# A change to a kernel

A Trainium2 kernel in raw Bass for eight cores. Each change is traced through the code before it is run; then its result is given, and at the end why.

## The inputs

From the reference program:

~~~python
kernel_name = 'mk_conv_preact_d2_conv_nchw384_r4_d43596'
_drawn_inputs = setup_inputs
def setup_inputs(seed: int=0):
    np.random.seed(seed)
    _w = jnp.asarray
    def _rec_inputs():
        import jax
        import jax.numpy as jnp
        _gk = jax.random.key(seed)
        x = -0.0001538 + 1 * jax.random.normal(jax.random.fold_in(_gk, 1), (16, 96, 32, 32), jnp.float32)
        return x
    x = _rec_inputs()
    def _L0_conv_setup():
        import jax, jax.numpy as jnp
        import numpy as np
        B, C, H, W = (16, 96, 32, 32)
        NUM_HEADS = 8
        HEAD_DIM = C // NUM_HEADS
        SCALE = HEAD_DIM ** (-0.5)
        key = jax.random.key(seed)
        k0, k1, k2, k3 = jax.random.split(key, 4)
        s = 0.02
        return {'x': jax.random.normal(k0, (B, C, H, W), dtype=jnp.float32), 'w_qkv': jax.random.normal(k1, (3 * C, C), dtype=jnp.float32) * s, 'w_proj': jax.random.normal(k2, (C, C), dtype=jnp.float32) * s, 'b_proj': jax.random.normal(k3, (C,), dtype=jnp.float32) * s}
    _L0_conv_all = _L0_conv_setup()
    _L0_conv_in = {k: v for k, v in _L0_conv_all.items() if k in ('w_qkv', 'w_proj', 'b_proj')}
    del _L0_conv_all
    def _L1_conv_setup():
        import jax, jax.numpy as jnp
        import numpy as np
        B, C, H, W = (32, 96, 28, 28)
        E, HID, K = (4, 96, 2)
        key = jax.random.key(seed)
        ks = jax.random.split(key, 5)
        x = jax.random.normal(ks[0], (B, C, H, W), jnp.float32)
        gate_w = jax.random.normal(ks[1], (C, E), jnp.float32) * 0.02
        gate_b = jnp.zeros((E,), jnp.float32)
        w1 = jax.random.normal(ks[2], (E, HID, C), jnp.float32) * 0.02
        b1 = jnp.zeros((E, HID), jnp.float32)
        w2 = jax.random.normal(ks[3], (E, C, HID), jnp.float32) * 0.02
        b2 = jnp.zeros((E, C), jnp.float32)
        return {'x': x, 'gate_w': gate_w, 'gate_b': gate_b, 'w1': w1, 'b1': b1, 'w2': w2, 'b2': b2}
    _L1_conv_all = _L1_conv_setup()
    _L1_conv_in = {k: v for k, v in _L1_conv_all.items() if k in ('gate_w', 'gate_b', 'w1', 'b1', 'w2', 'b2')}
    del _L1_conv_all
    return {'x': x, 'L0_conv_w_qkv': _L0_conv_in['w_qkv'], 'L0_conv_w_proj': _L0_conv_in['w_proj'], 'L0_conv_b_proj': _L0_conv_in['b_proj'], 'L1_conv_gate_w': _L1_conv_in['gate_w'], 'L1_conv_gate_b': _L1_conv_in['gate_b'], 'L1_conv_w1': _L1_conv_in['w1'], 'L1_conv_b1': _L1_conv_in['b1'], 'L1_conv_w2': _L1_conv_in['w2'], 'L1_conv_b2': _L1_conv_in['b2']}
def setup_inputs(seed=0):
    import zlib
    import numpy as np
    out = dict(_drawn_inputs(seed))
    spreads = {'L1_conv_gate_b': (0.0, 0.8), 'L1_conv_b1': (0.0, 0.324), 'L1_conv_b2': (0.0, 0.1)}
    factors = {'L0_conv_w_qkv': 8.0,
     'L0_conv_w_proj': 8.0,
     'L0_conv_b_proj': 3.049,
     'L1_conv_gate_w': 8.0}
    for name, (base, spread) in spreads.items():
        noise = np.random.default_rng([zlib.crc32(name.encode()), seed]).standard_normal(out[name].shape)
        drawn = base * np.exp(spread * noise) if base else spread * noise
        out[name] = jnp.asarray(drawn.astype(out[name].dtype))
    for name, factor in factors.items():
        out[name] = (out[name] * factor).astype(out[name].dtype)
    return out
~~~

## The kernel

This version passes the check below. Parts that the changes do not touch are left out, as marked.

~~~python
import struct
from contextlib import ExitStack
import concourse.bass as bass
from concourse import mybir
ALU = mybir.AluOpType
ACT = mybir.ActivationFunctionType
AX = mybir.AxisListType
F32 = mybir.dt.float32
BF16 = mybir.dt.bfloat16
I32 = mybir.dt.int32
CORES = 8
B, C, H, W = 16, 96, 32, 32
OWN = B // CORES
OTHERS = B - OWN
PASSES = OTHERS // OWN
N = H * W
NH, D = 8, 12
HG = 4
UNITS = NH // HG
GROUP = D * HG
SCALE = float(D) ** -0.5
P = 128
HALF = 512
HALVES = N // HALF
KT = N // P
QT = HALF // P
PARTS = 3
PAIRS = PARTS * PARTS * D
ROWS = PAIRS + PARTS
ONES0 = 96
VW = 32
LW = VW // UNITS
DW = NH * HALF // P
E, HID, K = 4, 96, 2
BLK = E * HID // P
SHARE = P // E
TWO_ONES = struct.unpack("f", struct.pack("I", 0x3F803F80))[0]
GRP = 3
# ... lines 39 to 44 stand in the diff
ALL = OWN * STEPS
UNIT = KT
NUNITS = ALL // UNIT
# ... lines 48 to 60 stand in the diff
def steps_end(m):
# ... lines 62 to 80 stand in the diff
NORM = STATS + 2
GATE = ALL + 1
# ... lines 83 to 87 left out
Y_BANKS = (MXB, MXB + 1, MXB + 2, ACC, MXB)
# ... lines 89 to 91 left out
def redo(b, what, half=None):
    return REDO * b + what if half is None else REDO * b + REDO_HALF + 6 * half + what
def misc_jobs(mixing):
    at = {}
    def put(slot, *job):
        at.setdefault(slot, []).append(job)
    for r in range(OWN):
        put(FIRST_MEANS + 2 * r, "mean", r)
        put(FIRST_MEANS + 2 * r + 1, "dev", r)
# ... lines 101 to 108 stand in the diff
    put(NORM + 2, "dev", OWN)
    put(GATE, "gate", 0)
    if mixing:
        for i, slot in enumerate(HIDDEN_SLOTS):
# ... lines 113 to 122 left out
        for half in range(HALVES):
# ... lines 124 to 127 left out
def wait(eng, sem, value):
    if value > 0:
        eng.wait_ge(sem, value)
def search_place(t, i):
    _, tile, tiles, first = MAXIMA[share(t)]
    h, r = divmod(HG * (t - first) + i, tiles * HALVES)
    return h, tile + r // HALVES, r % HALVES
def attention_mixture_kernel(nc, x, x_rest, wqk, wv, wp, gw, gb, w1, b1, w2, b2, b2_tiles, ident, gavg, spread_den,
                             one_row, expert_rows, out):
    with ExitStack() as ctx:
        def sb(name, shape, dt=F32):
            return ctx.enter_context(nc.sbuf_tensor(name, shape, dt))
        def fixed(name):
            return ctx.enter_context(nc.semaphore(name))
        pass_sems = []
        def sem(name):
            pass_sems.append(fixed(name))
            return pass_sems[-1]
        ps = ctx.enter_context(nc.psum_tensor("ps", [P, 8, HALF], F32))
        X = sb("X", [C, OWN, N])
        xn = sb("xn", [C, OWN, N])
        Qs = sb("Qs", [P, OWN, HALVES, UNITS, HG, HALF], BF16)
        Ks = sb("Ks", [P, OWN, UNITS, HG, N], BF16)
        V = [sb(f"V{i}", [P, KT, NH, VW]) for i in range(OWN)]
        qkf = sb("qkf", [C, 2, N])
        rest = qkf[:].rearrange("c w (i n) -> c (w i) n", n=HALF)
        parts_all = sb("parts_all", [P, 2, PARTS, N], BF16)
        parts = parts_all[0:C]
        probs = sb("probs", [P, 2, HG, HALF])
        acc_sb = [sb(f"acc_sb{i}", [P, HALF]) for i in range(HALVES)]
        den = [sb(f"den{i}", [P, HALF]) for i in range(HALVES)]
        lc = [sb(f"lc{i}", [P, DW]) for i in range(HALVES)]
# ... lines 160 to 165 stand in the diff
        mts = sb("mts", [MR, P])
        mparts = sb("mparts", [MR, PARTS, P], BF16)
        identity = sb("identity", [P, P])
        gavg_sb = sb("gavg_sb", [C, C])
        wqk_sb = sb("wqk_sb", [C, 2, C])
# ... lines 171 to 181 left out
        ones = sb("ones", [P, P])
        warm = sb("warm", [P, P + HALF], BF16)
        tables = sb("tables", [P, 2])
# ... lines 185 to 187 left out
        dev, var, sd, nt, sc, bi = (sb(n, [C, ROUNDS]) for n in ("dev", "var", "sd", "nt", "sc", "bi"))
# ... lines 189 to 192 left out
        scale = sb("scale", [P, OWN, KT])
# ... lines 194 to 206 left out
        coef = [sb(f"coef{k}", [P, E, KT]) for k in range(K)]
# ... lines 208 to 219 stand in the diff
        arrived = fixed("arrived")
        go = {n: fixed(f"go_{n}") for n in ("pe", "act", "dve", "pool")}
        queued, shifted = fixed("queued"), sem("shifted")
        saved, more_in, redone, stored_again = fixed("saved"), fixed("more_in"), fixed("redone"), fixed("stored_again")
        x_in = [[sem(f"x_in{b}{i}") for i in range(HALVES)] for b in range(OWN)]
# ... lines 225 to 239 stand in the diff
        mparts_ready = sem("mparts_ready")
        mrow_in = [sem(f"mrow_in{i}") for i in range(2)]
        st_ready, exp_done, pv_done, acc_out = sem("st_ready"), sem("exp_done"), sem("pv_done"), sem("acc_out")
        lc_in, rl_ready, r_out, l_in = sem("lc_in"), sem("rl_ready"), sem("r_out"), sem("l_in")
        den_ready, on_ready = sem("den_ready"), sem("on_ready")
        first_spread, first_spread_out = sem("first_spread"), sem("first_spread_out")
        h_xn, e_in, e_out = sem("h_xn"), sem("e_in"), sem("e_out")
        scale_ready, cnt_in = sem("scale_ready"), sem("cnt_in")
        hid_ready, hid_out = sem("hid_ready"), sem("hid_out")
# ... lines 249 to 293 stand in the diff
                for k in range(PARTS):
                    sp.wait_ge(mparts_ready, PARTS * m + k + 1)
                    sp.dma_start(Qs[PAIRS + k:PAIRS + k + 1, b, half, g, :, tile * P:(tile + tiles) * P],
                                 mparts[0:HG * tiles, k, :]).then_inc(mrow_in[m % 2], 16)
            def collect_den(hh):
                half = hh % HALVES
                sp.wait_ge(acc_out, hh + 1)
                sp.dma_start(lc[half][:], acc_sb[half][D:P:LW, :]).then_inc(lc_in, 16)
            def spread_den_rows(hh):
                half = hh % HALVES
                sp.wait_ge(rl_ready, hh + 1)
                sp.dma_start(r_dram[half].rearrange("h (c w) -> (h c) w", w=DW), lc[half][:]).then_inc(r_out, 16)
# ... lines 306 to 341 stand in the diff
                todo[3 * UNIT + 1] = [(load_image_parts, 1)]
                for slot in sorted(todo):
# ... lines 344 to 378 stand in the diff
            run_pass()
            results = [(b, i, slice(i * HALF, (i + 1) * HALF)) for b in range(OWN) for i in range(HALVES)]
# ... lines 381 to 415 left out
        def _(pe):
            def run_pass(mixing):
                jobs, number = misc_jobs(mixing)
                def turn(*job):
# ... lines 420 to 426 stand in the diff
                def dev_(r):
                    pe.wait_ge(gn_in, 2 * r + 2)
                    turn("dev", r)
                    pe.matmul(ps[0:C, MISC, 0:1], gavg_sb[:], dev[:, r:r + 1],
                              start=True, stop=True).then_inc(misc_ready, 1)
# ... lines 432 to 442 stand in the diff
                    turn("v", b, i)
                    n = KT // 2
                    for k in range(n):
                        kt = i * n + k
                        mm = pe.matmul(ps[:, MISC, k * C:(k + 1) * C], xn[:, b, kt * P:(kt + 1) * P], wv_sb[:],
                                       start=True, stop=True)
                    mm.then_inc(misc_ready, 1)
# ... lines 450 to 457 stand in the diff
                    pe.wait_ge(negm_ready, m + 1)
                    turn("max", m)
                    pe.transpose(ps[0:rows, MISC, 0:P], negm[m % 2][:, 0:rows], identity[:]).then_inc(misc_ready, 1)
# ... lines 461 to 532 left out
                def do_jobs(slot):
                    for job in jobs.get(slot, ()):
                        does[job[0]](*job[1:])
                def score_t(a, j):
                    m = share(a)
                    u, tile, tiles, first = MAXIMA[m]
                    b, half, g = unit(u)
                    queries = tiles * P
# ... lines 541 to 546 stand in the diff
                        pe.wait_ge(exp_done, score + 1)
                    elif searched is not None:
                        pe.wait_ge(max_done, searched + 1)
                    for n in range(QT // tiles):
                        kt = (a - first) * (QT // tiles) + n
                        mm = pe.matmul(ps[:, bank, n * queries:(n + 1) * queries],
                                       Ks[0:ROWS, b, g, j, kt * P:(kt + 1) * P],
                                       Qs[0:ROWS, b, half, g, j, tile * P:tile * P + queries], start=True, stop=True)
                    mm.then_inc(st_ready, 1)
                def score_m(t, i):
# ... lines 557 to 568 stand in the diff
                              start=True, stop=True).then_inc(mx_ready, 1)
                def prob_v(a, part):
                    u, tile, tiles, first = MAXIMA[share(a)]
# ... lines 572 to 574 left out
                    todo = {1: (0,), 2: (1,), 3: (2, 3)}[part] if several == QT else (0,) if part == (2 if a < LATE // HG else 3) else ()
# ... lines 576 to 584 left out
                    for n in todo:
                        kt = (a - first) * several + n
                        for j in range(HG):
                            mm = pe.matmul(ps[VW * j:VW * (j + 1), ACC, tile * P:tile * P + queries],
                                           V[b][:, kt, HG * g + j, :], probs[:, a % 2, j, n * queries:(n + 1) * queries],
# ... lines 590 to 611 stand in the diff
                    for j in range(HG):
                        if a is not None:
# ... lines 614 to 616 left out
                        if a and j:
# ... lines 618 to 625 stand in the diff
                done, spreads = 0, 0
# ... lines 627 to 691 left out
        def _(act):
            def run_pass(mixing):
# ... lines 694 to 699 left out
                def v(b, i):
# ... lines 701 to 704 left out
                    src = ps[:, MISC, 0:n * C].rearrange("p (k h d) -> p k h d", k=n, d=D)
                    for g in range(UNITS):
                        heads = slice(HG * g, HG * (g + 1))
                        ins = nc.scalar.copy(V[b][:, i * n:(i + 1) * n, heads, LW * g:LW * g + D], src[:, :, heads, :])
                    ins.then_inc(misc_out, 1)
# ... lines 710 to 718 stand in the diff
                    left("max", m)
                    wait(act, mparts_ready, PARTS * m)
                    nc.scalar.copy(mts[0:rows], ps[0:rows, MISC, 0:P]).then_inc(misc_out, 1)
# ... lines 722 to 728 left out
                def do_jobs(slot):
                    for job in jobs.get(slot, ()):
                        if job[0] in does:
                            does[job[0]](*job[1:])
# ... lines 733 to 738 left out
                def copy_acc(hh):
                    act.wait_ge(pv_done, HSTEPS * (hh + 1))
                    wait(act, on_ready, hh - 1)
                    nc.scalar.copy(acc_sb[hh % HALVES][:], ps[:, ACC, :]).then_inc(acc_out, 1)
                deviation(0)
                def first_mid_part(i):
# ... lines 745 to 769 stand in the diff
                        if j == 2:
# ... lines 771 to 778 stand in the diff
                        weight_exp(0)
# ... lines 780 to 786 left out
                if mixing:
# ... lines 788 to 796 left out
                    for slot in range(SLOTS + 5, SLOTS + 8):
# ... lines 798 to 803 stand in the diff
            act.wait_ge(flags_ready, 1)
            done = act.value_load(complete[0:1, 0:1], min_val=0, max_val=1)
            with act.If(done == 0):
# ... lines 807 to 811 left out
                for b in range(OWN):
                    act.wait_ge(redone, redo(b, REDO_COPY))
                    nc.scalar.copy(coef_t[:], ps[0:E * KT, MISC, 0:P]).then_inc(redone, 1)
                    for half in range(HALVES):
                        cols = slice(half * HALF, (half + 1) * HALF)
# ... lines 817 to 822 left out
        def _(dve):
            def over_e(v):
                return v.unsqueeze(2).broadcast_to([P, KT, E])
            def run_pass(mixing):
# ... lines 827 to 862 left out
                def seed(r):
# ... lines 864 to 867 left out
                    nc.vector.tensor_scalar(sc[:, it].bitcast(I32), sc[:, it].bitcast(I32), -1, GUESS,
                                            ALU.mult, ALU.add).then_inc(newton_in, 1)
                def normalise(r, half):
                    cols = slice(half * HALF, (half + 1) * HALF)
                    return nc.vector.tensor_scalar(xn[:, r % OWN, cols], X[:, r % OWN, cols], sc[:, r:r + 1],
                                                   bi[:, r:r + 1], ALU.mult, ALU.add)
# ... lines 874 to 888 stand in the diff
                    left("proj", hh)
                    nc.vector.tensor_tensor(X[:, b, cols], ps[0:C, MISC, :], X[:, b, cols], ALU.add).then_inc(misc_out, 1)
# ... lines 891 to 972 left out
                def do_jobs(slot):
                    for job in jobs.get(slot, ()):
                        if job[0] in does:
                            does[job[0]](*job[1:])
# ... lines 977 to 982 left out
                image_stats(0)
# ... lines 984 to 1012 stand in the diff
                                negm[m % 2][:, 0:HG * tiles].rearrange("p (h t) -> p h t", h=HG),
                                hm[u % 2][:, :, tile:tile + tiles, :], AX.X, ALU.max, negate=True).then_inc(negm_ready, 1)
# ... lines 1015 to 1101 left out
        def _(pool):
            def run_pass(mixing):
# ... lines 1104 to 1131 left out
                def split_max(m):
                    rows = HG * MAXIMA[m][2]
                    pool.wait_ge(misc_out, number["max", m] + 1)
                    if m:
                        pool.wait_ge(mrow_in[(m - 1) % 2], 16 * PARTS * ((m - 1) // 2 + 1))
                    split([mparts[0:rows, i, :] for i in range(PARTS)], mts[0:rows], max_parts)
                def split_qk(which):
# ... lines 1139 to 1149 stand in the diff
                    pool.wait_ge(l_in, 16 * (hh + 1))
                    if hh >= HALVES:
                        pool.wait_ge(misc_ready, number["proj", hh - HALVES] + 1)
                    nc.gpsimd.tensor_tensor(on[half][:], acc_sb[half][:], den[half][:], ALU.mult).then_inc(on_ready, 1)
                todo = {}
                for m in range(len(MAXIMA)):
# ... lines 1156 to 1165 stand in the diff
                todo[UNIT + 2] = [(split_qk, 0)]
# ... lines 1167 to 1170 left out
                if mixing:
                    for half in range(HALVES):
                        cols = slice(half * HALF, (half + 1) * HALF)
                        pool.wait_ge(y_out, half + 1)
# ... lines 1175 to 1180 stand in the diff
                for g in range(UNITS):
                    ins = nc.gpsimd.memset(V[i][:, :, HG * g:HG * (g + 1), LW * g + D:LW * g + D + 1], 1.0)
                ins.then_inc(set_up, 1)
            nc.gpsimd.memset(ones[:], 1.0).then_inc(set_up, 1)
# ... lines 1185 to 1202 left out
    wqk = np.stack([w[i].reshape(UNITS, HG, D, C).transpose(3, 0, 2, 1).reshape(C, C) for i in range(2)], axis=1)
# ... lines 1204 to 1231 left out
    for core in range(CORES):
# ... lines 1233 to 1241 left out
~~~

## The check

Each version is built for the chip and then run in the instruction-level simulator with its race detector on. The run must end, and the outputs must be finite and agree with the reference within bounds. A version can fail by a data race, a semaphore race, a deadlock, NaN or inf, wrong values, a read of memory that it has not written, or a refusal by the build. The simulator fills memory that was never written with NaN and refuses most reads of bytes that still belong to an earlier tile.

## Change 1, to the kernel above

~~~diff
--- before.py
+++ after.py
@@ -39,6 +39,7 @@
 EPS = 1e-5
 DURING_SEARCH = OWN
 GUESS = 0x5F3759DF
+LEAST = -3.0e38
 NEWTON_STEPS = 3
 ROUNDS = 2 * OWN
 STEPS = KT * UNITS * HALVES
@@ -48,13 +49,14 @@
 HSTEPS = UNITS * KT
 LEAD = 11
 SLOTS = ALL + LEAD
-START = 5
-FIRST_SHARES = (1,) * QT
-MAXIMA = tuple((0, sum(FIRST_SHARES[:i]), n, sum(FIRST_SHARES[:i]) * UNIT // QT)
-               for i, n in enumerate(FIRST_SHARES)) + tuple((u, 0, QT, UNIT * u) for u in range(1, NUNITS))
+SHARED = HG * QT
+MAXIMA = tuple((u, 0, QT, UNIT * u) for u in range(NUNITS))
 SC, MXB, ACC, MISC = 0, 3, 6, 7
 ROT = 3
-FIRST_BANKS = (SC, SC + 1, SC + 2, ACC)
+PAD_BANKS = (SC, SC + 1, SC + 2)
+PIECE_BANKS = (MXB + 2, ACC, ACC, ACC)
+SECOND_BANKS = (SC, SC + 1, SC + 2, ACC)
+SECOND = {UNIT: (0,), UNIT + 1: (1,), UNIT + 2: (2, 3)}
 FIRST_MEANS = -5
 def share(t):
     return max(m for m, (_, _, _, first) in enumerate(MAXIMA) if first <= t)
@@ -62,19 +64,19 @@
     _, _, tiles, first = MAXIMA[m]
     return first + tiles * UNIT // QT
 def attended(slot):
-    if slot >= UNIT + LEAD:
-        return slot - LEAD
-    return {START + a * (UNIT + LEAD - START) // UNIT: a for a in range(UNIT)}.get(slot)
+    return slot - LEAD if slot >= LEAD else None
+def searched(t):
+    return SHARED + HG * (t - UNIT)
 LATE = HG * (ALL - LEAD)
-LATE_RING = (SC, SC + 1, SC + 2, MXB + 1, MXB + 2, MXB)
+LATE_RING = (SC, SC + 1, SC + 2, MXB, MXB + 1, MXB + 2)
 SCORE_BANKS = [SC + i % ROT for i in range(LATE)] + [
     LATE_RING[(LATE % ROT + n) % len(LATE_RING)] for n in range(HG * LEAD)]
 def tile_before(i):
     before = [n for n in range(i) if SCORE_BANKS[n] == SCORE_BANKS[i]]
     if before:
         return before[-1], None
-    searched = [m for m in range(HG * ALL) if MXB + m % ROT == SCORE_BANKS[i]]
-    return None, searched[-1] if searched else None
+    last = [m for m in range(searched(ALL)) if MXB + m % ROT == SCORE_BANKS[i]]
+    return None, last[-1] if last else None
 def acc_slot(hh):
     return LEAD + HSTEPS * (hh + 1)
 STATS = acc_slot(1) + 13
@@ -101,8 +103,8 @@
     for m in range(len(MAXIMA)):
         put(steps_end(m), "max", m)
     for i in range(2):
-        put(i - 1, "v", 0, i)
-        put(START + 1 + 3 * i, "v", 1, i)
+        put(UNIT - 2 + i, "v", 0, i)
+        put(UNIT + 1 + i, "v", 1, i)
     for hh in range(OWN * HALVES - 1):
         put(acc_slot(hh) + 8, "proj", hh)
     put(NORM, "mean", OWN)
@@ -160,6 +162,8 @@
         den_t = sb("den_t", [P, QT * NH])
         den_rows = sb("den_rows", [P, QT * P])
         on = [sb(f"on{i}", [P, HALF]) for i in range(HALVES)]
+        q0, k1, kd = on[0], den[0], den[1]
+        raise_by = probs[:].rearrange("p t h n -> p (t h) n")
         MR = HG * QT
         hm = [sb(f"hm{i}", [P, HG, QT, HALVES]) for i in range(2)]
         negm = [sb(f"negm{i}", [P, MR]) for i in range(2)]
@@ -208,12 +212,12 @@
         coef_t = sb("coef_t", [E * KT, P])
         expert_sb = sb("expert_sb", [E * KT, KT, P])
         b2_tiles_sb = sb("b2_tiles_sb", [E * KT, KT, C])
-        q_dram = nc.dram_tensor("q_scratch", (OWN, HALVES, UNITS, PARTS * D, HG * HALF), BF16).ap()
-        k_dram = nc.dram_tensor("k_scratch", (OWN, UNITS, PARTS * D, HG * N), BF16).ap()
+        q_dram = nc.dram_tensor("q_scratch", (OWN, HALVES, PARTS, UNITS, D, HG * HALF), BF16).ap()
+        k_dram = nc.dram_tensor("k_scratch", (OWN, PARTS, UNITS, D, HG * N), BF16).ap()
         r_dram = nc.dram_tensor("r_scratch", (HALVES, NH, HALF), F32).ap()
         queue = nc.dram_tensor("queue", (OTHERS, C, N), F32).ap()
         queue_next = nc.dram_tensor("queue_next", (OTHERS - OWN, C, N), F32).ap()
-        w_first, w_in = [fixed(f"w_first{i}") for i in range(2)], fixed("w_in")
+        w_mean, w_qk, w_in = fixed("w_mean"), fixed("w_qk"), fixed("w_in")
         key_ones, v_zero, set_up, chain_s = fixed("key_ones"), fixed("v_zero"), fixed("set_up"), fixed("chain_s")
         warm_set, flags_ready = fixed("warm_set"), fixed("flags_ready")
         stored = fixed("stored")
@@ -225,15 +229,15 @@
         chain_v, chain_p = sem("chain_v"), sem("chain_p")
         gn_in, gn_sd, gn_out = sem("gn_in"), sem("gn_sd"), sem("gn_out")
         newton_in, newton_out = sem("newton_in"), sem("newton_out")
-        xn_first, xn_ready = sem("xn_first"), sem("xn_ready")
-        first_mm, first_hi, first_rest, first_mid, first_parts = (
-            sem("first_mm"), sem("first_hi"), sem("first_rest"), sem("first_mid"), sem("first_parts"))
-        first_parts_v = sem("first_parts_v")
+        xn_first, xn_ready = [sem(f"xn_first{i}") for i in range(HALVES)], sem("xn_ready")
+        pad_mm, q0_ready, k1_ready, kd_ready = sem("pad_mm"), sem("q0_ready"), sem("k1_ready"), sem("kd_ready")
+        differ, raised_by = sem("differ"), sem("raised_by")
+        first_mm, first_hi, first_rest = sem("first_mm"), sem("first_hi"), sem("first_rest")
+        first_mid, first_mid_p, first_parts = sem("first_mid"), sem("first_mid_p"), sem("first_parts")
         second_mm, second_out, parts_ready = sem("second_mm"), sem("second_out"), sem("parts_ready")
-        k_out = [[sem(f"k_out{b}{g}") for g in range(UNITS)] for b in range(OWN)]
-        q_out = [[[sem(f"q_out{b}{i}{g}") for g in range(UNITS)] for i in range(HALVES)] for b in range(OWN)]
+        k_out = [[sem(f"k_out{b}{k}") for k in range(PARTS)] for b in range(OWN)]
+        q_out = [[sem(f"q_out{b}{i}") for i in range(HALVES)] for b in range(OWN)]
         k_in = [[sem(f"k_in{b}{g}") for g in range(UNITS)] for b in range(OWN)]
-        qk_more = sem("qk_more")
         q_in = [[[sem(f"q_in{b}{i}{g}") for g in range(UNITS)] for i in range(HALVES)] for b in range(OWN)]
         misc_ready, misc_out = sem("misc_ready"), sem("misc_out")
         mx_ready, max_done, negm_ready = sem("mx_ready"), sem("max_done"), sem("negm_ready")
@@ -249,45 +253,37 @@
         y_ready, y_out = sem("y_ready"), sem("y_out")
         res_ready = [sem(f"res_ready{b}") for b in range(OWN)]
         PIECES = ((1, 0), (1, 1), (0, 0), (0, 1))
-        POOL_PIECES, DVE_PIECES = (0, 3), (1, 2)
-        WEIGHTS_FIRST = ((gavg_sb, gavg), (wqk_sb, wqk))
+        K_PIECES, Q_PIECES = (0, 1), (2, 3)
         WEIGHTS = ((wv_sb, wv), (identity, ident), (wp_sb, wp), (gw_sb, gw), (w1_sb, w1), (b1_sb, b1), (w2_sb, w2),
                    (b2_sb, b2), (spread_sb, spread_den), (one_row_sb, one_row))
         W_ALL = 16 * (len(WEIGHTS) + 1)
         WEIGHTS_MORE = ((expert_sb, expert_rows), (b2_tiles_sb, b2_tiles))
-        def k_stored(b, g):
-            return 16 * PARTS if (b, g) == (0, 0) else 16
+        def q_stored(b, half):
+            return 16 * PARTS if (b, half) == (0, 0) else 16
         def unit(u):
             b, i = divmod(u, HALVES * UNITS)
             return b, i // UNITS, i % UNITS
         block = ctx.enter_context(nc.Block())
         @block.sync
         def _(sp):
-            def store_k(b, g, ks=slice(0, PARTS)):
-                sp.dma_start(k_dram[b, g].rearrange("(k d) (h n) -> (d h) k n", d=D, n=N)[:, ks],
-                             parts[g * GROUP:(g + 1) * GROUP, 1, ks]).then_inc(k_out[b][g], 16)
-            def store_q(b, half, g, ks=range(PARTS)):
-                for k in ks:
-                    sp.dma_start(q_dram[b, half, g].rearrange("(d k) (h n) -> d k h n", k=PARTS, n=HALF)[:, k],
-                                 parts[g * GROUP:(g + 1) * GROUP, 0, k, half * HALF:(half + 1) * HALF]).then_inc(
-                                     q_out[b][half][g], 16)
-            def load_k(b, g, pair=None):
-                sp.wait_ge(k_out[b][g], k_stored(b, g))
-                heads = slice(0, HG) if pair is None else slice(2 * pair, 2 * pair + 2)
-                n = (heads.stop - heads.start) * N
-                first = heads.start * N
-                sp.dma_start(Ks[0:PAIRS, b, g, heads].rearrange("p h n -> p (h n)"),
-                             k_dram[b, g, :, first:first + n].unsqueeze(1).broadcast_to(
-                                 [PARTS * D, PARTS, n])).then_inc(qk_more if pair else k_in[b][g], 16)
-            def load_q(b, half, g, pair=None):
-                sp.wait_ge(q_out[b][half][g], 16 * PARTS)
-                heads = slice(0, HG) if pair is None else slice(2 * pair, 2 * pair + 2)
-                n = (heads.stop - heads.start) * HALF
-                first = heads.start * HALF
+            def store_k(b, k):
+                sp.dma_start(k_dram[b, k].rearrange("g d (h n) -> (g d h) n", n=N), parts[:, 1, k]).then_inc(
+                    k_out[b][k], 16)
+            def store_q_part(b, half, k):
+                sp.dma_start(q_dram[b, half, k].rearrange("g d (h n) -> (g d h) n", n=HALF),
+                             parts[:, 0, k, half * HALF:(half + 1) * HALF]).then_inc(q_out[b][half], 16)
+            def store_q(b, half):
+                sp.dma_start(q_dram[b, half].rearrange("k g d (h n) -> (g d h) k n", n=HALF),
+                             parts[:, 0, :, half * HALF:(half + 1) * HALF]).then_inc(q_out[b][half], 16)
+            def load_k(b, g, k):
+                sp.wait_ge(k_out[b][k], 16)
+                sp.dma_start(Ks[k * PARTS * D:(k + 1) * PARTS * D, b, g].rearrange("p h n -> p (h n)"),
+                             k_dram[b, k, g].unsqueeze(1).broadcast_to([D, PARTS, HG * N])).then_inc(k_in[b][g], 16)
+            def load_q(b, half, g):
+                sp.wait_ge(q_out[b][half], q_stored(b, half))
                 for c in range(PARTS):
-                    sp.dma_start(Qs[c * PARTS * D:(c + 1) * PARTS * D, b, half, g, heads].rearrange("p h n -> p (h n)"),
-                                 q_dram[b, half, g, :, first:first + n]).then_inc(
-                                     qk_more if pair else q_in[b][half][g], 16)
+                    sp.dma_start(Qs[c * PARTS * D:(c + 1) * PARTS * D, b, half, g].rearrange("p h n -> p (h n)"),
+                                 q_dram[b, half, :, g].rearrange("k d n -> d k n")).then_inc(q_in[b][half][g], 16)
             def place_max(m):
                 u, tile, tiles, _ = MAXIMA[m]
                 b, half, g = unit(u)
@@ -306,36 +302,32 @@
                 sp.wait_ge(r_out, 16 * (hh + 1))
                 sp.dma_start(den[half][:], r_dram[half].unsqueeze(1).broadcast_to([NH, LW, HALF])).then_inc(l_in, 16)
             def run_pass():
-                sp.wait_ge(first_hi, 2)
-                store_k(0, 0, slice(0, 1))
-                sp.wait_ge(first_hi, 3)
-                store_q(0, 0, 0, (0,))
-                sp.wait_ge(first_mid, 2)
-                store_k(0, 0, slice(1, 2))
-                sp.wait_ge(first_parts, 1)
-                sp.wait_ge(first_parts_v, 1)
-                store_k(0, 0, slice(2, 3))
-                sp.wait_ge(first_mid, 3)
-                store_q(0, 0, 0, (1,))
-                sp.wait_ge(first_parts_v, 2)
-                store_q(0, 0, 0, (2,))
+                sp.wait_ge(first_hi, len(K_PIECES))
+                store_k(0, 0)
+                sp.wait_ge(first_mid, len(K_PIECES))
+                store_k(0, 1)
+                sp.wait_ge(first_hi, len(K_PIECES) + 1)
+                store_q_part(0, 0, 0)
+                sp.wait_ge(first_parts, len(K_PIECES))
+                store_k(0, 2)
+                sp.wait_ge(first_mid_p, 1)
+                store_q_part(0, 0, 1)
                 sp.wait_ge(key_ones, 1)
-                load_k(0, 0, 0)
-                for pair in range(2):
-                    load_q(0, 0, 0, pair)
-                load_k(0, 0, 1)
-                store_k(0, 1)
-                store_q(0, 0, 1)
-                load_k(0, 1)
+                for k in range(PARTS):
+                    load_k(0, 1, k)
+                sp.wait_ge(first_parts, len(K_PIECES) + 1)
+                store_q_part(0, 0, 2)
                 load_q(0, 0, 1)
+                for k in range(PARTS):
+                    load_k(0, 0, k)
+                load_q(0, 0, 0)
                 todo = {}
                 for m in range(len(MAXIMA)):
                     todo.setdefault(steps_end(m) + 0.5, []).append((place_max, m))
                 for hh in range(OWN * HALVES - 1):
                     todo.setdefault(acc_slot(hh) + 0.6, []).append((collect_den, hh))
                     todo.setdefault(acc_slot(hh) + 3.6, []).append((spread_den_rows, hh))
-                todo[0] = [(store_half, 1)]
-                todo[0.2] = [(load_half, 1)]
+                todo[UNIT] = [(store_half, 1), (load_half, 1)]
                 todo[2 * UNIT + 1] = [(store_image, 0)]
                 todo[2 * UNIT + 2] = [(load_image_parts, 0)]
                 todo[3 * UNIT] = [(store_image, 1)]
@@ -344,35 +336,33 @@
                     for do, which in todo[slot]:
                         do(which)
             def store_half(half):
-                sp.wait_ge(first_parts, len(POOL_PIECES))
-                for g in range(UNITS):
-                    store_q(0, half, g)
+                sp.wait_ge(first_parts, len(PIECES))
+                store_q(0, half)
             def load_half(half):
                 for g in range(UNITS):
                     load_q(0, half, g)
             def store_image(qk):
                 sp.wait_ge(parts_ready, PARTS * (qk + 1))
-                for g in range(UNITS):
-                    if qk == 0:
-                        for half in range(HALVES):
-                            store_q(1, half, g)
-                    else:
-                        store_k(1, g)
+                if qk == 0:
+                    for half in range(HALVES):
+                        store_q(1, half)
+                else:
+                    for k in range(PARTS):
+                        store_k(1, k)
             def load_image_parts(qk):
                 for g in range(UNITS):
                     if qk == 0:
                         for half in range(HALVES):
                             load_q(1, half, g)
                     else:
-                        load_k(1, g)
+                        for k in range(PARTS):
+                            load_k(1, g, k)
             def load_image(b, src):
                 for half in range(HALVES):
                     cols = slice(half * HALF, (half + 1) * HALF)
                     sp.dma_start(X[:, b, cols], src[b, :, cols]).then_inc(x_in[b][half], 16)
-            load_image(0, x)
-            for i, (dst, src) in enumerate(WEIGHTS_FIRST):
-                sp.dma_start(dst[:], src).then_inc(w_first[i], 16)
-            load_image(1, x)
+            for b in range(OWN):
+                load_image(b, x)
             for dst, src in WEIGHTS:
                 sp.dma_start(dst[:], src).then_inc(w_in, 16)
             sp.dma_start(gb_sb[:], gb.partition_broadcast(P)).then_inc(w_in, 16)
@@ -420,7 +410,7 @@
                     wait(pe, misc_out, number[job])
                 def mean(r):
                     if r == 0:
-                        pe.wait_ge(w_first[0], 16)
+                        pe.wait_ge(w_mean, 16)
                     pe.wait_ge(gn_in, 2 * r + 1)
                     turn("mean", r)
                     pe.matmul(ps[0:C, MISC, 0:2], gavg_sb[:], mv[:, r], start=True, stop=True).then_inc(misc_ready, 1)
@@ -432,11 +422,35 @@
                 def keep_warm(n, bank):
                     for _ in range(n):
                         pe.matmul(ps[:, bank, :], warm[:, 0:P], warm[:, P:], start=True, stop=True)
-                def project_first(qk, half, i):
-                    pe.wait_ge(w_first[1], 16)
-                    pe.wait_ge(xn_first, half + 1)
-                    pe.matmul(ps[0:C, FIRST_BANKS[i], :], wqk_sb[:, qk, :], xn[:, 0, half * HALF:(half + 1) * HALF],
+                def project_pad(qk, half, i):
+                    pe.wait_ge(w_qk, 16)
+                    pe.wait_ge(xn_first[half], 1)
+                    for j in range(HG):
+                        mm = pe.matmul(ps[VW * j:VW * j + D, PAD_BANKS[i], :], wqk_sb[:, qk, j:GROUP:HG],
+                                       xn[:, 0, half * HALF:(half + 1) * HALF], start=True, stop=True)
+                    mm.then_inc(pad_mm, 1)
+                def project_first(i):
+                    which, half = PIECES[i]
+                    if i in Q_PIECES:
+                        pe.wait_ge(first_rest, i)
+                    pe.matmul(ps[0:C, PIECE_BANKS[i], :], wqk_sb[:, which, :], xn[:, 0, half * HALF:(half + 1) * HALF],
                               start=True, stop=True).then_inc(first_mm, 1)
+                def difference(n):
+                    qt, j = divmod(n, HG)
+                    if n == 0:
+                        pe.wait_ge(q0_ready, 1)
+                        pe.wait_ge(k1_ready, 1)
+                        pe.wait_ge(kd_ready, 1)
+                    wait(pe, raised_by, n - ROT + 1)
+                    pe.matmul(ps[:, SC + n % ROT, :], q0[VW * j:VW * j + D, qt * P:(qt + 1) * P],
+                              kd[VW * j:VW * j + D, :], start=True, stop=True).then_inc(differ, 1)
+                def score_half(n):
+                    qt, j = divmod(n, HG)
+                    if MXB + n % ROT == PIECE_BANKS[0] and n < ROT:
+                        pe.wait_ge(first_rest, 1)
+                    wait(pe, max_done, n - ROT + 1)
+                    pe.matmul(ps[:, MXB + n % ROT, :], q0[VW * j:VW * j + D, qt * P:(qt + 1) * P],
+                              k1[VW * j:VW * j + D, :], start=True, stop=True).then_inc(mx_ready, 1)
                 def v(b, i):
                     if b == 1:
                         pe.wait_ge(xn_ready, 1)
@@ -450,8 +464,10 @@
                 def project_second(i):
                     which, half = PIECES[i]
                     pe.wait_ge(xn_ready, 1)
-                    pe.wait_ge(first_rest, i + 1)
-                    pe.matmul(ps[0:C, FIRST_BANKS[i], :], wqk_sb[:, which, :], xn[:, 1, half * HALF:(half + 1) * HALF],
+                    if i == 0:
+                        pe.wait_ge(raised_by, SHARED)
+                        pe.wait_ge(first_rest, len(PIECES))
+                    pe.matmul(ps[0:C, SECOND_BANKS[i], :], wqk_sb[:, which, :], xn[:, 1, half * HALF:(half + 1) * HALF],
                               start=True, stop=True).then_inc(second_mm, 1)
                 def max_(m):
                     rows = HG * MAXIMA[m][2]
@@ -541,6 +557,8 @@
                     i = HG * a + j
                     if a == first and j == 0:
                         pe.wait_ge(mrow_in[m % 2], 16 * PARTS * (m // 2 + 1))
+                        pe.wait_ge(k_in[b][g], 16 * PARTS)
+                        pe.wait_ge(q_in[b][half][g], 16 * PARTS)
                     bank = SCORE_BANKS[i]
                     score, searched = tile_before(i)
                     if score is not None:
@@ -557,12 +575,10 @@
                     u, tile, tiles, first = MAXIMA[share(t)]
                     b, half, g = unit(u)
                     h, qt, kh = search_place(t, i)
-                    m = HG * t + i
+                    m = searched(t) + i
                     if t % UNIT == 0 and i == 0:
-                        pe.wait_ge(k_in[b][g], 16)
+                        pe.wait_ge(k_in[b][g], 16 * PARTS)
                         pe.wait_ge(q_in[b][half][g], 16 * PARTS)
-                    if t == 1 and i == 0:
-                        pe.wait_ge(qk_more, 16 + 16 * PARTS)
                     wait(pe, max_done, m - ROT + 1)
                     pe.matmul(ps[:, MXB + m % ROT, :], Qs[0:PAIRS, b, half, g, h, qt * P:(qt + 1) * P],
                               Ks[0:PAIRS, b, g, h, kh * HALF:(kh + 1) * HALF],
@@ -590,22 +606,34 @@
                                            start=a % HSTEPS == 0 and n == 0, stop=a % HSTEPS == HSTEPS - 1)
                         if n == several - 1:
                             mm.then_inc(pv_done, 1)
-                keep_warm(8, MXB)
+                for bank in PAD_BANKS:
+                    keep_warm(2, bank)
+                keep_warm(2, MXB)
                 do_jobs(FIRST_MEANS)
                 keep_warm(2, MXB)
                 do_jobs(FIRST_MEANS + 1)
                 keep_warm(8, MXB)
-                for i, (which, half) in enumerate(PIECES):
-                    project_first(which, half, i)
-                keep_warm(18, MXB)
+                project_pad(0, 0, 0)
+                project_pad(1, 1, 1)
                 do_jobs(FIRST_MEANS + 2)
-                keep_warm(2, MXB)
+                project_pad(1, 0, 2)
                 do_jobs(FIRST_MEANS + 3)
-                keep_warm(2, MXB)
-                pe.wait_ge(w_in, W_ALL)
-                do_jobs(-1)
-                keep_warm(2, MXB)
-                for slot in range(SLOTS):
+                for i in K_PIECES:
+                    project_first(i)
+                for n in range(SHARED + 2):
+                    if n == 5:
+                        project_first(2)
+                    if n == 10:
+                        project_first(3)
+                    if n == 13:
+                        pe.wait_ge(w_in, W_ALL)
+                        do_jobs(UNIT - 2)
+                    if n < SHARED:
+                        difference(n)
+                    if n >= 2:
+                        score_half(n - 2)
+                do_jobs(UNIT - 1)
+                for slot in range(UNIT, SLOTS):
                     a = attended(slot)
                     if a == 0:
                         pe.wait_ge(second_out, len(PIECES))
@@ -618,8 +646,8 @@
                             prob_v(a - 1, j)
                         if j == 2:
                             do_jobs(slot)
-                    if slot < len(PIECES):
-                        project_second(slot)
+                    for i in SECOND.get(slot, ()):
+                        project_second(i)
                 keep_warm(3, SCORE_BANKS[HG * (ALL - 1) - 1])
                 for j in range(1, HG):
                     prob_v(ALL - 1, j)
@@ -710,9 +738,8 @@
                 def second_qk(i):
                     which, half = PIECES[i]
                     act.wait_ge(second_mm, i + 1)
-                    act.wait_ge(first_parts, len(POOL_PIECES))
-                    act.wait_ge(first_parts_v, len(DVE_PIECES))
-                    nc.scalar.copy(qkf[:, which, half * HALF:(half + 1) * HALF], ps[0:C, FIRST_BANKS[i], :]).then_inc(
+                    act.wait_ge(first_parts, len(PIECES))
+                    nc.scalar.copy(qkf[:, which, half * HALF:(half + 1) * HALF], ps[0:C, SECOND_BANKS[i], :]).then_inc(
                         second_out, 1)
                 def max_(m):
                     rows = HG * MAXIMA[m][2]
@@ -745,25 +772,48 @@
                     which, half = PIECES[i]
                     act.wait_ge(first_rest, i + 1)
                     nc.scalar.copy(parts[:, which, 1, half * HALF:(half + 1) * HALF], rest[:, i]).then_inc(first_mid, 1)
-                for i, (which, half) in enumerate(PIECES):
+                def first_hi_part(i):
+                    which, half = PIECES[i]
                     act.wait_ge(first_mm, i + 1)
                     nc.scalar.copy(parts[:, which, 0, half * HALF:(half + 1) * HALF],
-                                   ps[0:C, FIRST_BANKS[i], :]).then_inc(first_hi, 1)
-                    if i:
-                        first_mid_part(i - 1)
-                first_mid_part(len(PIECES) - 1)
+                                   ps[0:C, PIECE_BANKS[i], :]).then_inc(first_hi, 1)
+                def raise_(n):
+                    act.wait_ge(differ, n + 1)
+                    wait(act, max_done, n - 2 * HG + 1)
+                    nc.scalar.activation(raise_by[:, n % (2 * HG)], ps[:, SC + n % ROT, :], ACT.Relu).then_inc(raised_by, 1)
+                act.wait_ge(gn_out, 1)
+                nc.scalar.activation(xn[:, 0, HALF:N], X[:, 0, HALF:N], ACT.Identity, bias=bi[:, 0:1],
+                                     scale=sc[:, 0:1]).then_inc(xn_first[1], 1)
+                act.wait_ge(pad_mm, 2)
+                nc.scalar.copy(k1[:], ps[:, PAD_BANKS[1], :]).then_inc(k1_ready, 1)
                 deviation(1)
-                nc.scalar.activation(tables[:, 0:1], tables[:, 0:1], ACT.Exp, scale=0.0)
+                first_hi_part(0)
+                first_hi_part(1)
+                raise_(0)
+                first_mid_part(0)
+                raise_(1)
+                first_mid_part(1)
+                for n in range(2, SHARED):
+                    raise_(n)
+                    if n == 4:
+                        first_hi_part(2)
+                    if n == 8:
+                        first_hi_part(3)
+                    if n == SHARED - 2:
+                        do_jobs(UNIT - 2)
                 act.wait_ge(gn_out, 2)
                 nc.scalar.activation(xn[:, 1, :], X[:, 1, :], ACT.Identity, bias=bi[:, 1:2],
                                      scale=sc[:, 1:2]).then_inc(xn_ready, 1)
-                do_jobs(-1)
-                for slot in range(SLOTS + 1):
+                do_jobs(UNIT - 1)
+                nc.scalar.activation(tables[:, 0:1], tables[:, 0:1], ACT.Exp, scale=0.0)
+                for slot in range(UNIT, SLOTS + 1):
                     a = attended(slot)
                     for j in range(HG):
                         if a is not None and a < ALL:
                             if j == 0:
                                 wait(act, pv_done, a - 1)
+                            if a == 0 and j == 0:
+                                act.wait_ge(max_done, SHARED)
                             act.wait_ge(st_ready, HG * a + j + 1)
                             nc.scalar.activation(probs[:, a % 2, j, :], ps[:, SCORE_BANKS[HG * a + j], :], ACT.Exp,
                                                  scale=SCALE).then_inc(exp_done, 1)
@@ -771,8 +821,8 @@
                             if a and a % HSTEPS == 0:
                                 copy_acc(a // HSTEPS - 1)
                             do_jobs(slot)
-                    if slot < len(PIECES):
-                        second_qk(slot)
+                    for i in SECOND.get(slot, ()):
+                        second_qk(i)
                     if slot == GATE + 1:
                         gate_exp(0)
                     if slot == GATE + 3:
@@ -798,6 +848,8 @@
                         do_jobs(slot)
                 else:
                     weight_exp(1)
+            nc.scalar.dma_start(gavg_sb[:], gavg).then_inc(w_mean, 16)
+            nc.scalar.dma_start(wqk_sb[:], wqk).then_inc(w_qk, 16)
             act.wait_ge(warm_set, 2)
             nc.scalar.activation(tables[:, 1:2], tables[:, 0:1], ACT.Sqrt)
             run_pass(True)
@@ -874,15 +926,17 @@
                 def first_rest_of(i):
                     which, half = PIECES[i]
                     dve.wait_ge(first_hi, i + 1)
-                    nc.vector.tensor_tensor(rest[:, i], ps[0:C, FIRST_BANKS[i], :],
+                    nc.vector.tensor_tensor(rest[:, i], ps[0:C, PIECE_BANKS[i], :],
                                             parts[:, which, 0, half * HALF:(half + 1) * HALF],
                                             ALU.subtract).then_inc(first_rest, 1)
-                def first_last_of(i):
-                    which, half = PIECES[i]
-                    cols = slice(half * HALF, (half + 1) * HALF)
-                    dve.wait_ge(first_mid, i + 1)
-                    nc.vector.tensor_tensor(parts[:, which, 2, cols], rest[:, i], parts[:, which, 1, cols],
-                                            ALU.subtract).then_inc(first_parts_v, 1)
+                def largest(n):
+                    qt, j = divmod(n, HG)
+                    dve.wait_ge(raised_by, n + 1)
+                    dve.wait_ge(mx_ready, n + 1)
+                    tile_ = raise_by[:, n % (2 * HG)]
+                    nc.vector.tensor_tensor_reduce(out=tile_, in0=ps[:, MXB + n % ROT, :], in1=tile_, scale=1.0,
+                                                   scalar=LEAST, op0=ALU.add, op1=ALU.max,
+                                                   accum_out=hm[0][:, j, qt, 0:1]).then_inc(max_done, 1)
                 def proj(hh):
                     b, half = divmod(hh, HALVES)
                     cols = slice(half * HALF, (half + 1) * HALF)
@@ -984,29 +1038,38 @@
                 do_jobs(FIRST_MEANS)
                 do_jobs(FIRST_MEANS + 1)
                 inverse(0)
-                for half in range(HALVES):
-                    normalise(0, half).then_inc(xn_first, 1)
-                for i in range(len(PIECES) - 1):
-                    first_rest_of(i)
-                for i in DVE_PIECES:
-                    first_last_of(i)
-                first_rest_of(len(PIECES) - 1)
+                normalise(0, 0).then_inc(xn_first[0], 1)
                 image_stats(1)
+                dve.wait_ge(pad_mm, 1)
+                nc.vector.tensor_copy(q0[:], ps[:, PAD_BANKS[0], :]).then_inc(q0_ready, 1)
                 do_jobs(FIRST_MEANS + 2)
+                dve.wait_ge(pad_mm, 3)
+                dve.wait_ge(k1_ready, 1)
+                nc.vector.tensor_tensor(kd[:], ps[:, PAD_BANKS[2], :], k1[:], ALU.subtract).then_inc(kd_ready, 1)
                 do_jobs(FIRST_MEANS + 3)
+                first_rest_of(0)
                 inverse(1)
-                for slot in range(SLOTS + 1):
+                first_rest_of(1)
+                for qt in range(QT):
+                    for j in range(HG):
+                        largest(HG * qt + j)
+                    if qt < len(Q_PIECES):
+                        first_rest_of(Q_PIECES[qt])
+                dve.wait_ge(max_done, SHARED)
+                nc.vector.tensor_scalar(negm[0][:].rearrange("p (h t) -> p h t", h=HG), hm[0][:, :, :, 0], -1.0, None,
+                                        ALU.mult).then_inc(negm_ready, 1)
+                for slot in range(UNIT, SLOTS + 1):
                     if slot < ALL:
                         m = share(slot)
                         u, tile, tiles, _ = MAXIMA[m]
                         for i in range(HG):
-                            n = HG * slot + i
+                            n = searched(slot) + i
                             h, qt, kh = search_place(slot, i)
                             dve.wait_ge(mx_ready, n + 1)
                             nc.vector.tensor_reduce(hm[u % 2][:, h, qt, kh:kh + 1], ps[:, MXB + n % ROT, :],
                                                     AX.X, ALU.max).then_inc(max_done, 1)
                         if slot + 1 == steps_end(m):
-                            dve.wait_ge(max_done, HG * (slot + 1))
+                            dve.wait_ge(max_done, searched(slot + 1))
                             if m >= 2:
                                 dve.wait_ge(misc_ready, number["max", m - 2] + 1)
                             nc.vector.tensor_reduce(
@@ -1139,11 +1202,10 @@
                     pool.wait_ge(second_out, 2 if which == 1 else 4)
                     if which == 0:
                         for half in range(HALVES):
-                            for g in range(UNITS):
-                                pool.wait_ge(q_out[0][half][g], 16 * PARTS)
+                            pool.wait_ge(q_out[0][half], q_stored(0, half))
                     else:
-                        for g in range(UNITS):
-                            pool.wait_ge(k_out[0][g], k_stored(0, g))
+                        for k in range(PARTS):
+                            pool.wait_ge(k_out[0][k], 16)
                     split([parts[:, which, i, :] for i in range(PARTS)], qkf[:, which], qk_parts)
                 def normalise_out(hh):
                     half = hh % HALVES
@@ -1156,10 +1218,15 @@
                     todo.setdefault(steps_end(m), []).append((split_max, m))
                 for hh in range(OWN * HALVES - 1):
                     todo.setdefault(acc_slot(hh) + 7.5, []).append((normalise_out, hh))
-                for i in POOL_PIECES:
-                    which, half = PIECES[i]
+                for i, (which, half) in enumerate(PIECES):
                     cols = slice(half * HALF, (half + 1) * HALF)
-                    pool.wait_ge(first_mid, i + 1)
+                    if i in K_PIECES:
+                        pool.wait_ge(first_mid, i + 1)
+                    else:
+                        pool.wait_ge(first_rest, i + 1)
+                        nc.gpsimd.tensor_tensor(parts[:, which, 1, cols], rest[:, i],
+                                                ones[0:C, 0:1].broadcast_to([C, HALF]), ALU.mult).then_inc(first_mid_p, 1)
+                        pool.wait_ge(first_mid_p, i - len(K_PIECES) + 1)
                     nc.gpsimd.tensor_tensor(parts[:, which, 2, cols], rest[:, i], parts[:, which, 1, cols],
                                             ALU.subtract).then_inc(first_parts, 1)
                 todo[NORM + 2.5] = [(newton, DURING_SEARCH)]
@@ -1175,6 +1242,8 @@
                         nc.gpsimd.tensor_tensor(res[:, 0, cols], res[:, 0, cols], X[:, 0, cols], ALU.add).then_inc(res_ready[0], 1)
             nc.gpsimd.memset(Ks[ONES0:P].rearrange("p s g h n -> p (s g h n)").bitcast(F32), TWO_ONES).then_inc(key_ones, 1)
             pool.wait_ge(key_ones, 1)
+            for half in range(HALVES):
+                pool.wait_ge(xn_first[half], 1)
             for i in range(OWN):
                 nc.gpsimd.memset(V[i][:], 0.0).then_inc(v_zero, 1)
                 pool.wait_ge(v_zero, i + 1)
~~~

### Trace

1. Hunks in order.
- Constants: `LEAST`, `SHARED`=16, whole-unit `MAXIMA`, `PAD_BANKS` 0-2, `PIECE_BANKS` (5,6,6,6), `SECOND_BANKS`, `SECOND`.
- `attended`, `searched`, reordered `LATE_RING`, `tile_before`; the `v` job slots.
- Aliases: `q0`=`on[0]`, `k1`=`den[0]`, `kd`=`den[1]`, `raise_by`=`probs`.
- DRAM scratch axes, semaphores, SP stores and loads, weight DMAs moved to ACT.
- PE: `project_pad`, `difference`, `score_half`, bank changes, new prologue; loops start at slot 8.
- ACT: half of `xn`, `k1`, `raise_`, fewer mid parts.
- DVE: `q0`, `kd`, `largest`, first `negm`.
- Pool: middle parts of the Q pieces, new waits, set-up wait.

2. Constants give STEPS 32, ALL 64, UNIT 8, SLOTS 75. `MAXIMA` is (u,0,4,8u), so `steps_end(m)`=8(m+1). `searched(8)`=16 and `searched(64)`=240. Sixteen `score_half` increments plus 56·4 later ones make 240 `mx_ready`, and `max_done` likewise. In `score_t` the name `searched` is assigned locally, but that function never calls it; `score_m` and DVE call the global one. No collision.

3. What does the first search compute? Column g·48+d·4+h follows from `transpose(3, 0, 2, 1)`; `j:GROUP:HG` picks the 12 dims of head j, g=0. `project_pad(0,0,0)` is Q half 0, `(1,1,1)` K half 1, `(1,0,2)` K half 0. `kd` = K0−K1, so relu(q·kd)+q·k1 is the larger of the two scores at each column, and the max over 512 columns covers 1024 keys. `negm[0]` is −max in (h t) order, as the other units write it. Right.

4. Does the full-partition copy `q0[:]` from `ps[:, PAD_BANKS[0], :]` meet unwritten PSUM in rows 12-31 of each quadrant? `for bank in PAD_BANKS: keep_warm(2, bank)` writes all 128 rows of banks 0, 1 and 2 first with `ps[:, bank, :]`, and PE matmuls complete in order by the Trainium skill's TensorE page. Finite everywhere; later matmuls read only `VW*j:VW*j+D`.

5. Operand legality. `difference` has K=12 at start partition 32j on both operands, up to 96, which the TensorE page lists among tile positions. Successive row tiles go to different banks, and bank reuse waits for `raised_by`, so two row tiles do not share a bank in flight. `largest` reads one PSUM and one SBUF tensor. `difference`, `score_half`, `kd` and the Pool multiply are fp32 ops with matching start partitions.

6. PSUM banks 0-2. `difference(0)` waits `q0_ready`, `k1_ready` and `kd_ready`, which free banks 0, 1 and 2. Trip 3 waits raised_by 1, trip 9 waits 7, trip 15 waits 13: each is the reader of the same bank. `project_second(0)` waits raised_by 16. Score tile 0 in bank 0 follows `second_out` 4, waited at a=0 in slot 11. Closed.

7. Banks 3-6. `score_half(2)` goes to bank 5, held by piece 0: it waits `first_rest` 1, and that DVE read followed `first_hi` 1. Trip 15 waits max_done 13. Piece 2 into bank 6 waits first_rest 2; piece 3 waits 3; `project_second(3)` comes after first_rest 4. The first `score_m` has m=16, bank 4, wait 14. Closed.

8. Late ring. 212%3=2, so tile 212 takes bank 2, tile 213 bank 3, 214 bank 4, 215 bank 5. The last searches are 237, 238, 239 in banks 3, 4, 5; waits 238, 239, 240 are reachable. The trailing `keep_warm` index 251 is now bank 5, the same tile index as before; the `prob_v` waits that precede it are left out, but are counted by tile.

9. Does the prologue deadlock? PE: mean0, dev0, pad 0, pad 1, mean1, pad 2, dev1, pieces 0 and 1. ACT gives `xn_first[1]` after gn_out 1, then `k1` after pad_mm 2, then `deviation(1)`. DVE: normalise, stats, q0, mean1, kd (pad_mm 3), dev1, rest 0, inverse(1), rest 1. Rest 0 needs hi 0, which follows `deviation(1)`; that needs dev1, already passed by DVE. No cycle.

10. Loop by hand. n=5: `project_first(2)` needs first_rest 2, given before any `largest`. ACT does hi(2) after raise 4, whose difference left PE at n=4. DVE asks rest(2) after `largest(3)`, needing score_half(3), issued at n=5 with max_done 1. n=10: piece 3 needs first_rest 3; score_half(7) at n=9 needs max_done 5, `largest(4)`, which follows rest(2). ACT hi(3) after raise 8 waits first_mm 4; raise 8 needs max_done 1. n=14: ACT takes `v` 0 after raise 14, while PE issued it at 13 and goes on. Last: score_half(15) needs max_done 13. Free of a cycle.

11. Aliased SBUF. `raise_(8)` waits max_done 1, so slot 0 of `raise_by` is free; `raise_(15)` waits 8. The first exp over `probs` waits `max_done` SHARED. `on[0]` and `den` are rewritten only after `acc_out`, which follows PE's later `pv_done`, hence all score_half reads. `qkf` is overwritten by `second_qk` after first_parts 4, which covers ACT's mids and Pool's reads.

12. DRAM mapping. `store_k` rows (g d h) match the 96 partitions. `load_k` puts key part k, dim d, copy c in row 36k+3d+c; `load_q` puts query part k, dim d in row 36c+3d+k. Row 36c+3d+k pairs key part c with query part k: nine pairs. Three DMAs give 48 on each `k_in` and `q_in`; waits ask `16 * PARTS`. `q_out[0][0]` gets 48 and `q_stored` says so; others 16.

13. SP order against producers: hi 2, mid 2, hi 3, first_parts 2, mid_p 1, parts 3. ACT makes exactly two `first_mid`, Pool two `first_mid_p` and four `first_parts`. `store_half` waits 4, which chains through first_rest 4 to hi 4. `split_qk` waits every q and k store. `load_k` follows key_ones, covering rows 96-107.

14. Jobs. Order is v00 (6), v01 (7), max0 (8), v10, v11 (9, 10). PE and ACT both run slots 6 and 7 in the prologue, then start at 8; the `v` copy is shown on ACT. DVE starts at 8 with m=1, giving negm_ready 2 at slot 15. `hm[0]` index 1 is never read before unit 2 writes it.

15. Pool set-up now waits on `xn_first`. Would xn need Pool? The `warm` writer is left out, so this cannot be settled there; no printed line on the xn path waits for `set_up`. Pool reads `ones` after its own memset; whether a self-wait on `set_up` stands in between is left out. `xn_first` is a pass semaphore, but this wait precedes Pool's pass.

16. No printed line fails. The riskiest access is the `raise_by` overlay on `probs`, closed by `act.wait_ge(max_done, SHARED)`; next the 128-row copies from pad banks, closed by the `keep_warm` writes. Residual risk lies in the unseen `ones` wait and in the builder's acceptance of `tensor_tensor_reduce` with max, on which the Trainium skill does not say. The forecast is a pass.

Verdict before the run: it passes the check (chance of passing: 76 in 100).

### Result

The version passed the check.

## Why change 1 passed

A near version failed with a data race:

~~~text
PsumBankConflict: PSUM bank conflict (core 0): PE WRITE(ps) and the earlier DVE READ(ps) both use PSUM bank 6, partitions 0-31, and nothing orders them: the earlier instruction is DVE instruction #31 and engine PE is only synchronized with DVE instructions through #25.
Prior Instruction I-5350 : DVE TensorTensor wait:S[first_hi]>=2 out=[dt.float32@qkf_set+512:[[2048, 96], [1, 512]]] in=[dt.float32@ps_set+3072:[[4096, 96], [1, 512]], dt.bfloat16@parts_all_set+3584:[[6144, 96], [1, 512]]] op=AluOpType.subtract  update:S[first_rest]++1
[cut]
~~~

From that version to this one:

~~~diff
--- before.py
+++ after.py
@@ -432,5 +432,6 @@
                 def project_first(i):
                     which, half = PIECES[i]
-                    wait(pe, first_rest, i - 1)
+                    if i in Q_PIECES:
+                        pe.wait_ge(first_rest, i)
                     pe.matmul(ps[0:C, PIECE_BANKS[i], :], wqk_sb[:, which, :], xn[:, 0, half * HALF:(half + 1) * HALF],
                               start=True, stop=True).then_inc(first_mm, 1)
~~~

The weakest place is bank 6. `PIECE_BANKS = (MXB + 2, ACC, ACC, ACC)` puts pieces 1, 2 and 3 there in turn, so pieces 2 and 3 each overwrite the bank that DVE reads in `first_rest_of` for the piece before. The k-th increment of `first_rest` marks the end of the read of piece k-1. Piece 2 therefore needs a count of 2, and piece 3 a count of 3. `pe.wait_ge(first_rest, i)` asks for exactly that. It also covers ACT's copy of the same bank, because `first_rest_of` waits for `first_hi`.

The near version had `wait(pe, first_rest, i - 1)`: count 1 for piece 2 and 2 for piece 3, one too few. Only piece 2 was left unordered by this: before piece 3, `score_half(7)` waits `max_done` 5, which `largest(4)` gives after `first_rest_of(2)` on DVE. Its message shows the read that was left unordered. The DVE instruction waits `S[first_hi]>=2`, reads `ps_set+3072` (3072 = 6 · 512, bank 6) and writes `qkf_set+512`, which is `rest[:, 1]`, so it is `first_rest_of(1)`, DVE instruction #31. PE was ordered only through #25. The PE instruction is cut from the message, but in PE's printed order `project_first(2)` is the next write to bank 6 after the one that #31 reads, and its wait of 1 covers only `first_rest_of(0)`.

The deciding rule is in the message and in the Trainium skill's PSUM page: two engines must not use one bank and quadrant unordered.

Before the change `FIRST_BANKS` gave each piece its own bank, so no first piece overwrote another.

The trace in hindsight. The forecast was right. Step 7 decided it: "Piece 2 into bank 6 waits first_rest 2; piece 3 waits 3" names the two waits that the near version had one short. Of the two, only piece 2's was a fault there, since the `max_done` 5 of step 10 already put piece 3 after `first_rest_of(2)`.



Step 8 rested on left-out `prob_v` waits. Step 15 left open the writer of `warm` and a wait before Pool reads `ones`. Step 16 left open whether the builder takes `tensor_tensor_reduce` with max. The run settles these for the build and the simulator: the instruction was accepted, and neither a deadlock nor an unordered read of `ones` was reported. No chip run is shown.

To carry over. When several results are put through one PSUM bank in turn, check that the wait before write i counts the completed read of result i-1, including that read's own increment; a count one short orders only the reader before it.
